# A change to a kernel

A Trainium2 kernel in raw Bass for eight cores. Each change is traced through the code before it is run; then its result is given, and at the end why.

## The inputs

The reference program's inputs, by name, type and shape, before any split over the cores:

~~~text
x: float32 [8, 128, 512]
ctx_4096: float32 [8, 128, 512]
mask_BxSxS2_bk0: bool [8, 128, 128]
L0_attn_q_codes: int32 [512, 4096]
L0_attn_q_scales: float32 [4, 4096]
L0_attn_k_codes: int32 [512, 1024]
L0_attn_k_scales: float32 [4, 1024]
L0_attn_v_codes: int32 [512, 1024]
L0_attn_v_scales: float32 [4, 1024]
L0_attn_o_codes: int32 [4096, 512]
L0_attn_o_scales: float32 [32, 512]
L0_xattn_position_bias: float32 [32, 128, 128]
L0_xattn_ln_weight: float32 [512]
L0_xattn_w_q: float32 [4096, 512]
L0_xattn_w_k: float32 [4096, 512]
L0_xattn_w_v: float32 [4096, 512]
L0_xattn_w_out: float32 [512, 4096]
L0_ffn_gate_w: float32 [8, 512]
L0_ffn_lora_A: float32 [8, 64, 512]
L0_ffn_lora_B: float32 [8, 512, 64]
L1_attn_Wq: float32 [512, 512]
L1_attn_Wk: float32 [512, 128]
L1_attn_Wv: float32 [512, 128]
L1_attn_Wo: float32 [512, 512]
L1_xattn_Wq: float32 [512, 4096]
L1_xattn_bq: float32 [4096]
L1_xattn_Wkv: float32 [512, 2048]
L1_xattn_bkv: float32 [2048]
L1_xattn_Wo: float32 [4096, 512]
L1_xattn_bo: float32 [512]
L1_ffn_weight: float32 [512, 512]
L1_ffn_bias: float32 [512]
L1_ffn_lora_A: float32 [3, 16, 512]
L1_ffn_lora_B: float32 [3, 512, 16]
L1_ffn_lora_start_indices: int32 [4]
~~~

## The kernel

This version passes the check below. Parts that the changes do not touch are left out, as marked.

~~~python
from contextlib import ExitStack
import numpy as np
import concourse.bass as bass
from concourse import mybir
F32 = mybir.dt.float32
F32R = mybir.dt.float32r
I32 = mybir.dt.int32
U8 = mybir.dt.uint8
ALU = mybir.AluOpType
ACT = mybir.ActivationFunctionType
AX = mybir.AxisListType
CORES = 8
S = 128
D = 512
KT = D // 128
NH, HD = 32, 128
G = 4
STEPS = NH // G
NKV = 8
HW1 = D // NH
E, RANK = 8, 64
ADAPTERS, AR = 3, 16
EPS = 1e-5
MASKED = -1e30
HI, LO = 0, 1
TILE = 512
BLOCK = KT * TILE
RAW_SLOTS = 5
SPLIT_SLOTS = 5
NARROW_LAG = 3
BCAST_AHEAD = 3
SELFATT, CROSS0, NARROW, CROSS1 = 0, 1, 2, 3
NORM_OF = {SELFATT: 0, CROSS0: 1, "moe": 2, NARROW: 3, CROSS1: 4, "ffn": 5}
LATE_KV = {0: "k", 1: "v"}
# ... lines 35 to 54 left out
def block_order():
    def steps(layer):
        return [block for s in range(STEPS + 2) for block in step_blocks(layer, s)]
    return ([(SELFATT, "k", 0), (SELFATT, "v", 0)] + steps(SELFATT) + [(CROSS0, "k", 1)] + steps(CROSS0)
            + [("moe", "a", 0), (CROSS1, "k", 1), ("moe", "b", 0), (NARROW, "q", 0), (CROSS1, "v", 0), (NARROW, "o", 0)]
            + steps(CROSS1) + [("ffn", "w", 0)])
ORDER = block_order()
BLOCKS = len(ORDER)
NUMBER = {block: n for n, block in enumerate(ORDER)}
CODE_NUMBER = {}
for _n, _block in enumerate(ORDER):
    if _block[0] == SELFATT:
        CODE_NUMBER[_n] = len(CODE_NUMBER)
CODE_BLOCKS = list(CODE_NUMBER)
CODE_END = max(CODE_NUMBER) + 1
SCALE_ROWS = 64
assert len(CODE_NUMBER) * KT <= 2 * SCALE_ROWS
EARLY_ROWS = [9, 13, 19, 6 * KT]
CODE_ROWS = KT * len(CODE_NUMBER)
def rows_until(n):
    if n + 1 < len(EARLY_ROWS):
        return EARLY_ROWS[n + 1]
    return KT * len([m for m in CODE_NUMBER if m <= n + BCAST_AHEAD])
def pool_tiles(n):
    return 0 if n in CODE_NUMBER else 2
POOL_TILES = [(n, t) for n in range(BLOCKS) for t in range(pool_tiles(n))]
POOL_LOW_BEFORE = [sum(pool_tiles(m) for m in range(n)) for n in range(BLOCKS + 1)]
SPLIT_BEFORE = [sum(m not in CODE_NUMBER for m in range(n)) for n in range(BLOCKS + 1)]
def as_f32(ap):
    return ap.bitcast(F32)
def nothing(*_):
    pass
def product(pe, out, stationary, moving, first, last, each=nothing, between=nothing):
    for kt in range(KT):
        each(HI, kt)
        for part in (HI, LO):
            pe.matmul(out, stationary(HI, kt), moving(part, kt), start=first and kt == 0 and part == HI, stop=False,
                      skip_group_check=True)
    between()
    for kt in range(KT):
        each(LO, kt)
        done = pe.matmul(out, stationary(LO, kt), moving(HI, kt), start=False, stop=last and kt == KT - 1,
                         skip_group_check=True)
    return done
def product_f32(pe, out, stationary, moving, first, last, each=nothing, between=nothing):
    for kt in range(KT):
        each(kt)
        if kt == KT // 2:
            between()
        done = pe.matmul(out, stationary(kt), moving(kt), start=first and kt == 0, stop=last and kt == KT - 1,
                         skip_group_check=True)
    return done
def heads4(ap):
    return ap.rearrange("p (h k) -> p h k", h=G)
def split_end(task):
    n = NUMBER[task]
    end = n + BCAST_AHEAD + 1
    beyond = SPLIT_SLOTS - BCAST_AHEAD
    return min(end + min(max(end + 1 - CODE_END, 0) // 2, beyond), BLOCKS)
class WeightStream:
    def __init__(self, nc, ctx, dram):
        self.dram = dram
        self.raw = ctx.enter_context(nc.sbuf_tensor("weights_raw", [128, RAW_SLOTS, BLOCK], F32))
        self.split = ctx.enter_context(nc.sbuf_tensor("weights_split", [128, SPLIT_SLOTS, 2, BLOCK], F32R))
        self.loaded = [[ctx.enter_context(nc.semaphore(f"block_loaded{i}_{half}")) for half in range(2)]
                       for i in range(RAW_SLOTS)]
        def sem(name):
            return ctx.enter_context(nc.semaphore(name))
        self.dequantized = sem("tile_dequantized")
# ... lines 124 to 127 left out
        self.next = {"load": 0, "high": 0, "pool": 0, "dve": 0}
    def _take(self, who, end):
        first = self.next[who]
        self.next[who] = max(first, end)
        return range(first, end)
    def raw_tiles(self, n, a, z):
        return self.raw[:, n % RAW_SLOTS, a * TILE:z * TILE]
    def split_tiles(self, n, part, a, z):
        return self.split[:, n % SPLIT_SLOTS, part, a * TILE:z * TILE]
    def wait_loaded(self, eng, n, half):
        eng.wait_ge(self.loaded[n % RAW_SLOTS][half], 16 * (n // RAW_SLOTS + 1))
    def load(self, sp, end):
        for n in self._take("load", end):
            layer, kind, i = ORDER[n]
            for half in range(2):
                a, z = KT // 2 * half, KT // 2 * (half + 1)
                old = n - RAW_SLOTS
                if old in CODE_NUMBER:
                    sp.wait_ge(self.used, old + 1)
                elif old >= 0:
                    if pool_tiles(old) > a:
                        sp.wait_ge(self.pool_low, POOL_LOW_BEFORE[old] + min(pool_tiles(old), z))
                    if pool_tiles(old) < z:
                        sp.wait_ge(self.dve_low, SPLIT_BEFORE[old] + 1)
                to = self.raw_tiles(n, a, z)
                if n in CODE_NUMBER:
                    to = to.bitcast(I32)
                sp.dma_start(to, self.dram[layer, kind][i, :, a * TILE:z * TILE]).then_inc(self.loaded[n % RAW_SLOTS][half], 16)
    def high(self, act, end, hold=0):
        half = KT // 2
        for unit in self._take("high", 2 * end - hold):
            n, h = unit // 2, unit % 2
            if n in CODE_NUMBER:
                continue
            if h == 0:
                if n >= SPLIT_SLOTS:
                    act.wait_ge(self.used, n - SPLIT_SLOTS + 1)
            self.wait_loaded(act, n, h)
            act.activation(self.split_tiles(n, HI, half * h, half * (h + 1)),
                           self.raw_tiles(n, half * h, half * (h + 1)), ACT.Copy).then_inc(self.high_done, 1)
    def low_gpsimd(self, pool, end, hold=0):
        for unit in self._take("pool", POOL_LOW_BEFORE[end] - hold):
            n, t = POOL_TILES[unit]
            pool.wait_ge(self.high_done, 2 * SPLIT_BEFORE[n] + 1 + t // 2)
            pool.tensor_tensor(self.split_tiles(n, LO, t, t + 1), self.raw_tiles(n, t, t + 1),
                               as_f32(self.split_tiles(n, HI, t, t + 1)), ALU.subtract).then_inc(self.pool_low, 1)
    def low_vector(self, dve, end):
        for n in self._take("dve", end):
            if n in CODE_NUMBER:
                continue
            a = pool_tiles(n)
            dve.wait_ge(self.high_done, 2 * SPLIT_BEFORE[n] + 2)
            dve.tensor_tensor(self.split_tiles(n, LO, a, KT), self.raw_tiles(n, a, KT),
                              as_f32(self.split_tiles(n, HI, a, KT)), ALU.subtract).then_inc(self.dve_low, 1)
    def wait_ready(self, pe, n):
        pe.wait_ge(self.pool_low, POOL_LOW_BEFORE[n + 1])
        pe.wait_ge(self.dve_low, SPLIT_BEFORE[n + 1])
    def wait_dequantized(self, pe, n, t):
        pe.wait_ge(self.dequantized, KT * CODE_NUMBER[n] + t + 1)
    def tile(self, n, t, part):
        return self.split_tiles(n, part, t, t + 1)
def decoder(nc, a, out):
    with ExitStack() as ctx:
        def sb(name, shape, dt=F32):
            return ctx.enter_context(nc.sbuf_tensor(name, shape, dt))
        def sem(name):
            return ctx.enter_context(nc.semaphore(name))
        stream = WeightStream(nc, ctx, a["blocks"])
# ... lines 196 to 206 left out
        qT, kT_step = sb("qT", [128, G, S]), sb("kT_step", [128, G, S])
# ... lines 208 to 226 left out
        head_mask = sb("head_mask", [128, 3, G, S])
# ... lines 228 to 231 left out
        small_raw = sb("small_raw", [128, KT, 2 * 128 + E + ADAPTERS * AR])
# ... lines 233 to 240 left out
        bias_o, bias_ffn = sb("bias_o", [128, D]), sb("bias_ffn", [128, D])
        (prob, key, rest, share0, share1, shares, rank_first) = (sb(n, [128, E]) for n in (
            "prob", "key", "rest", "share0", "share1", "shares", "rank_first"))
        best0, best1, neg_top, total, inverse, best_key = (sb(n, [128, 1]) for n in (
            "best0", "best1", "neg_top", "total", "inverse", "best_key"))
        hidden = direct
        narrow_k_products = masked_scores[:, 0:128], masked_scores[:, 128:256]
        n_starts = a["starts"].shape[0]
        up_w = sb("up_w", [ADAPTERS * AR, D])
        starts_i, starts_f = sb("starts_i", [128, n_starts], I32), sb("starts_f", [128, n_starts])
        batch_number = sb("batch_number", [128, 1])
        begun, begun_count = sb("begun", [128, n_starts]), sb("begun_count", [128, 1])
        adapter_number, adapter_on = sb("adapter_number", [128, ADAPTERS]), sb("adapter_on", [128, ADAPTERS])
        down, downT = sb("down", [128, ADAPTERS * AR]), probsT[0:ADAPTERS * AR, 0:S]
        banks = {n: ctx.enter_context(nc.psum_tensor(n, [128, TILE], F32)) for n in (
            "y_bank", "proj0_bank", "proj1_bank", "turn0_bank", "turn1_bank", "score_bank", "probsT_bank", "outT_bank")}
        y_bank, proj0, proj1, turn0, turn1, score0, probsT_bank, outT_bank = (b[:] for b in banks.values())
        early_rows = rows_until(NUMBER[SELFATT, "q", 1] - 1)
        def bcast_bank(r):
            free = (proj1, turn1, outT_bank, probsT_bank) if r < early_rows else (proj1, turn1)
            return free[r % len(free)]
        def bcast_before(r):
            same = [old + 1 for old in range(r) if bcast_bank(old) is bcast_bank(r)]
            return same[-1] if same else 0
        norm_banks = (turn0, score0)
        gate = probsT_bank[:, 0:E]
        def slot(layer, s):
            return s % (3 if layer == NARROW else 2)
        TAILS = ((CROSS0, STEPS - 1), (CROSS1, STEPS - 1))
        HALVES = ((0, range(G // 2)), (1, range(G // 2, G)))
        def parts(layer, s):
            return HALVES if (layer, s) in TAILS else ((1, range(G)),)
        def query_parts(layer, s):
            return HALVES if (layer, s) == (CROSS1, 0) else ((1, range(G)),)
        def cols_of(heads):
            return slice(heads.start * S, heads.stop * S)
        def is_second_half(layer, s, part):
            return (layer, s) in TAILS and part == 1
        def probs_slot(layer, s):
            return (probs[:, 0], probs[:, 1], masked_scores[:])[slot(layer, s)]
        def turned_probs(layer, s, part=1):
            if layer == NARROW and s % 2:
                return y_bank, q_tok[:]
            return turn0 if is_second_half(layer, s, part) else probsT_bank, probsT[:]
        def score_bank(layer, s, part=1):
            if layer == NARROW:
                return (score0, turn1, proj0)[slot(layer, s)]
            return turn1 if is_second_half(layer, s, part) else score0
        def query_bank(layer, s, part=1):
            return turn1 if part == 1 and len(query_parts(layer, s)) > 1 else turn0
        def attend_bank(layer, s, part=1):
            return score0 if is_second_half(layer, s, part) else outT_bank
        x_loaded, ident_loaded, context_loaded = sem("x_loaded"), sem("ident_loaded"), sem("context_loaded")
        scales_loaded = [sem(f"scales_loaded{i}") for i in range(2)]
        rope_loaded, tables_loaded, rows_loaded = sem("rope_loaded"), sem("tables_loaded"), sem("rows_loaded")
        small_loaded, causal_loaded, bias_v_loaded = sem("small_loaded"), sem("causal_loaded"), sem("bias_v_loaded")
        head_bias_loaded = [sem(f"head_bias_loaded{i}") for i in range(3)]
        stats_step, centered_ready, norm_turned = sem("norm_step"), sem("centered_ready"), sem("norm_turned")
        half_set = sem("half_set")
        mean_ready, squares_ready = sem("first_mean_ready"), sem("first_squares_ready")
        radicand_ready, factor_ready, rstd_ready = sem("radicand_ready"), sem("factor_ready"), sem("rstd_ready")
        xT_high, xT_ready = sem("xT_high"), sem("xT_ready")
        x_biased = sem("x_biased")
        scales_high, scales_ready, choice_ready = sem("scales_high"), sem("scales_ready"), sem("choice_ready")
        bcast_done = sem("scale_broadcast")
        context_high, context_ready = sem("context_high"), sem("context_ready")
        small_high, small_ready = sem("small_high"), sem("small_ready")
        mask_ready, head_mask_ready = sem("mask_ready"), sem("head_mask_ready")
        causal_ready = sem("causal_ready")
        act_read, dve_read = sem("projection_read_scalar"), sem("projection_read_vector")
        rotated, keys_rotated = sem("rotated"), sem("narrow_keys_rotated")
        q_turned, q_ready = sem("q_turned"), sem("qT_ready")
        k_turned, k_ready = sem("k_turned"), sem("kT_ready")
        scored, biased, maxed, exped = sem("scored"), sem("scores_masked"), sem("row_max"), sem("exped")
        inverted, probs_ready = sem("sum_inverted"), sem("probs_ready")
        probs_turned, probsT_ready, attended = sem("probs_turned"), sem("probsT_ready"), sem("attended")
        outT_high, outT_ready = sem("outT_high"), sem("outT_ready")
        kv1_done, kv1_ready = sem("kv1_done"), sem("kv1_ready")
        gated, gate_exped, gate_step = sem("gated"), sem("gate_exped"), sem("gate_step")
        narrow_out_ready, narrow_out_turned = sem("narrow_out_ready"), sem("narrow_out_turned")
        hidden_ready = sem("hidden_scaled")
        down_done, down_ready, down_turned, downT_ready = (sem(n) for n in (
            "down_done", "down_ready", "down_turned", "downT_ready"))
        adapter_step, numbers_set = sem("adapter_step"), sem("numbers_set")
        y_done, y_stored, out_ready = sem("y_done"), sem("y_stored"), sem("out_ready")
        tasks = [b for b in ORDER if b[1] in "qkv" and b[0] != "moe"]
        def reader(task):
            layer, kind, _ = task
            if layer in (SELFATT, NARROW):
                return "act" if kind == "v" else "dve"
            return "dve" if kind == "v" else "act"
        def bank_of(task):
            layer, kind, i = task
            if layer == NARROW or layer == SELFATT and kind == "q":
                return proj0
            if layer == SELFATT:
                return score0 if (kind, i) == ("v", 0) else y_bank
            if layer == CROSS0:
                return (proj0, proj1)[[t for t in tasks if t[0] == CROSS0].index(task) % 2]
            return proj1 if kind in "kv" and task != (CROSS1, "v", 1) else (proj0, proj1)[i % 2 if kind == "q" else 0]
# ... lines 341 to 344 left out
        def wait_read(eng, task):
            eng.wait_ge(act_read if reader(task) == "act" else dve_read, read_count[task])
        def bank_before(task):
            before = [t for t in tasks[:tasks.index(task)] if t[0] == task[0] and bank_of(t) is bank_of(task)]
            return before[-1] if before else None
        def at(layer, s, part=1):
            return STEPS * layer + s + 1 + sum(tail < (layer, s) for tail in TAILS) + is_second_half(layer, s, part)
        first_of_norm = {(SELFATT, "k", 0), (CROSS0, "q", 0), (NARROW, "q", 0), (CROSS1, "q", 0)}
        def q_turns(layer, s, part=1):
            if layer <= CROSS0:
                return STEPS * layer + s + 1
            return 2 * STEPS + 1 + (s + 1 + part if layer == CROSS1 and s == 0 else s + 2 if layer == CROSS1 else 0)
        def outs(layer, s=0, part=1):
            if layer == "moe":
                return at(CROSS0, STEPS - 1) + 1
            if layer == NARROW:
                return outs("moe") + 1
            return at(layer, s, part) - (STEPS - 2) * (layer == CROSS1)
        def lows(layer, s=0, part=1):
            return outs(layer, s, part) - STEPS
        def at_wide(layer, s, part=1):
            return at(layer, s, part) - STEPS * (layer > NARROW)
        def inversions(layer, s, part=1):
            padded = 0 if layer == SELFATT else at(*((layer, s, part) if layer == CROSS0 else TAILS[0])) - STEPS
            return at_wide(layer, s, part) + padded
        K_TURNS = {}
        for task in tasks:
            if task[1] == "k":
                K_TURNS[task] = len(K_TURNS) + 1
        NARROW_K_TURN = len(K_TURNS) + 1
        ROTATIONS = {}
        for task in [t for t in tasks if t[0] == SELFATT and t[1] in "kq"] + [(NARROW, "q", 0)]:
            ROTATIONS[task] = len(ROTATIONS) + 1
        block = ctx.enter_context(nc.Block())
        tables = [(ln_weight, "ln_weight"), (mask_bytes, "mask"), (cos1, "cos1"), (sin1, "sin1"), (kv_rows, "kv_rows"),
                  (bias_q, "bias_q"), (bias_k, "bias_k"), (up_w, "ffn_up"), (batch_number, "batch_number")]
        rows = [(bias_o, "bias_o"), (bias_ffn, "bias_ffn"), (starts_i, "starts")]
        @block.sync
        def _(sp):
            def load(end):
                stream.load(sp, end)
            sp.dma_start(ident[:], a["ident"]).then_inc(ident_loaded, 16)
            sp.dma_start(scales_raw[:, 0, :], a["scales0"][0]).then_inc(scales_loaded[0], 16)
            sp.dma_start(x[:], a["x"]).then_inc(x_loaded, 16)
            load(2)
            for to, name in ((cos0, "cos0"), (sin0, "sin0")):
                sp.dma_start(to[:], a[name]).then_inc(rope_loaded, 16)
            load(RAW_SLOTS)
            sp.dma_start(causal_raw[:], a["causal"]).then_inc(causal_loaded, 16)
            load(RAW_SLOTS + 2)
            sp.dma_start(scales_raw[:, 1, :], a["scales0"][1]).then_inc(scales_loaded[1], 16)
            load(RAW_SLOTS + 3)
            for to, name in tables:
                sp.dma_start(to[:], a[name]).then_inc(tables_loaded, 16)
            load(2 * RAW_SLOTS + 1)
            for to, name in rows:
                sp.dma_start(to[:], a[name].partition_broadcast(128)).then_inc(rows_loaded, 16)
            sp.dma_start(masked_scores[:], a["contextT"]).then_inc(context_loaded, 16)
            sp.dma_start(small_raw[:], a["small"]).then_inc(small_loaded, 16)
            for s in range(STEPS):
                load(NUMBER[CROSS0, "v", s])
                if s >= 3:
                    sp.wait_ge(biased, s - 3 + 1)
                sp.dma_start(head_mask[:, s % 3], a["position_bias"][s]).then_inc(head_bias_loaded[s % 3], 16)
                if s == 5:
                    sp.wait_ge(small_ready, 1)
                    sp.dma_start(bias_v, a["bias_v"].partition_broadcast(128)).then_inc(bias_v_loaded, 16)
            load(BLOCKS)
            for half in range(2):
                cols = slice(half * D // 2, (half + 1) * D // 2)
                sp.wait_ge(out_ready, half + 1)
                sp.dma_start(out[:, cols], x[:, cols]).then_inc(y_stored, 16)
            sp.wait_ge(y_stored, 32)
        @block.tensor
        def _(pe):
            def broadcast_row(r):
                if r % SCALE_ROWS == 0:
                    pe.wait_ge(choice_ready, 1)
                    pe.wait_ge(scales_ready, r // SCALE_ROWS + 1)
                if bcast_before(r) > 0:
                    pe.wait_ge(stream.dequantized, bcast_before(r))
                row = r % SCALE_ROWS
                pe.matmul(bcast_bank(r), row_choice[:, row:row + 1].broadcast_to([128, 128]),
                          scales[:, r // SCALE_ROWS, :], start=True, stop=True).then_inc(bcast_done, 1)
            def turn(bank, tok, last_inc, heads=range(G)):
                for h in heads:
                    last = pe.transpose(bank[:, h * 128:(h + 1) * 128], tok[:, h * 128:(h + 1) * 128], ident[:])
                last.then_inc(last_inc, 1)
            def broadcast_between(n, kt):
                if n < CODE_END:
                    first, end = rows_until(n - 1), rows_until(n)
                    for r in range(first + (end - first) * kt // 4, first + (end - first) * (kt + 1) // 4):
                        broadcast_row(r)
            def stay_busy(products):
                for _ in range(products):
                    pe.matmul(proj0, identR[:], causal4[:].rearrange("p h k -> p (h k)"), start=True, stop=True)
# ... lines 441 to 453 left out
            def wait_input(number, kt):
                if kt % 2 == 0:
                    pe.wait_ge(xT_high, 2 * number + kt // 2 + 1)
            def wait_input_low(number):
                pe.wait_ge(xT_ready, 2 * number)
            def project(task, between=nothing):
# ... lines 460 to 465 left out
                if layer == SELFATT:
                    def each_code(kt):
                        broadcast_between(n, kt)
                        if fresh:
                            wait_input(NORM_OF[layer], kt)
                        stream.wait_dequantized(pe, n, kt)
                    product_f32(pe, bank_of(task), lambda kt: xT_whole[:, kt, :], lambda kt: stream.raw_tiles(n, kt, kt + 1),
                                True, True, each_code, between).then_inc(used, 1)
                    return
                stream.wait_ready(pe, n)
                if task == (CROSS0, "k", 0):
                    pe.wait_ge(context_ready, 1)
                if task == (CROSS0, "v", 0):
                    pe.wait_ge(stream.dequantized, KT * len(CODE_NUMBER))
                src = contextT if kind in "kv" and layer in (CROSS0, CROSS1) else xT
                def each(part, kt):
                    if part == HI:
                        broadcast_between(n, kt)
                    if fresh and part == HI:
                        wait_input(NORM_OF[layer], kt)
                def before_low():
                    if fresh:
                        wait_input_low(NORM_OF[layer])
                    between()
                product(pe, bank_of(task), lambda p, kt: src[:, p, kt, :], lambda p, kt: stream.tile(n, kt, p),
                        True, True, each, before_low).then_inc(used, 1)
            def output(layer, s, between):
# ... lines 493 to 495 left out
                if layer == SELFATT:
                    def each_code(h):
                        broadcast_between(n, h)
                        if h == 0:
                            pe.wait_ge(outT_high, outs(layer, s))
                        stream.wait_dequantized(pe, n, h)
                    product_f32(pe, y_bank, lambda h: outT_whole[:, h * 128:(h + 1) * 128],
                                lambda h: stream.raw_tiles(n, h, h + 1), s == 0, s == STEPS - 1, each_code, between)\
                        .then_inc(used, 1)
                    return
                stream.wait_ready(pe, n)
                def each(part, h):
                    for half, heads in parts(layer, s):
                        if h == heads.start:
                            pe.wait_ge(*((outT_high, outs(layer, s, half)) if part == HI else (outT_ready, lows(layer, s, half))))
                product(pe, y_bank, lambda p, h: outT[:, p, h * 128:(h + 1) * 128], lambda p, h: stream.tile(n, h, p),
                        s == 0, s == STEPS - 1, each, between).then_inc(used, 1)
            def turn_probs(layer, s):
                for part, heads in parts(layer, s):
                    if layer == NARROW:
                        pe.wait_ge(exped, at(layer, s))
                    else:
                        pe.wait_ge(probs_ready, at_wide(layer, s, part))
                    turn(turned_probs(layer, s, part)[0], probs_slot(layer, s), probs_turned, heads)
# ... lines 520 to 571 left out
            def turn_q(layer, s):
                if layer == SELFATT:
                    pe.wait_ge(rotated, ROTATIONS[layer, "q", s])
                    if s == 0:
                        pe.wait_ge(k_ready, K_TURNS[layer, "k", 0])
                for part, heads in query_parts(layer, s):
                    if layer != SELFATT:
                        pe.wait_ge(act_read, read_count[layer, "q", s] - 1 + part)
                    turn(query_bank(layer, s, part), q_tok, q_turned, heads)
            def turn_k(task):
                layer, _, i = task
                if layer == SELFATT:
                    pe.wait_ge(rotated, ROTATIONS[task])
                else:
                    wait_read(pe, task)
                    if layer == CROSS1 and i > 0:
                        pe.wait_ge(k_ready, K_TURNS[task] - 1)
                turn(turn0 if layer == SELFATT else turn1, k_tok, k_turned)
            def turn_on_the_way(layer, s):
                if s <= STEPS:
                    turn_probs(layer, s - 1)
                if s < STEPS and layer != SELFATT:
                    turn_q(layer, s)
# ... lines 595 to 621 left out
            def whole_block(task, bank, stationary, first, last_of_sum, each=nothing, between=nothing):
                n = NUMBER[task]
                stream.wait_ready(pe, n)
                product(pe, bank, stationary, lambda p, kt: stream.tile(n, kt, p), first, last_of_sum, each, between)\
                    .then_inc(used, 1)
            def small_product(bank, cols, number, finished):
                product(pe, bank, lambda p, kt: xT[:, p, kt, :], lambda p, kt: small_w[:, p, kt, cols], True, True,
                        lambda part, kt: wait_input(number, kt) if part == HI else None,
                        lambda: wait_input_low(number)).then_inc(finished, 1)
# ... lines 631 to 660 left out
            def turn_narrow():
                pe.wait_ge(keys_rotated, 1)
                pe.wait_ge(k_ready, K_TURNS[CROSS1, "k", 1])
                pe.transpose(turn1[:, 0:128], k_tok[:, 0:128], ident[:]).then_inc(k_turned, 1)
                pe.wait_ge(rotated, ROTATIONS[NARROW, "q", 0])
                turn(turn0, q_tok, q_turned)
# ... lines 667 to 686 left out
            def turn_down():
                pe.wait_ge(down_ready, 1)
                pe.transpose(turn0[0:ADAPTERS * AR, 0:S], down[:], ident[:]).then_inc(down_turned, 1)
# ... lines 690 to 693 left out
        def _(act):
            def high(task, hold=0):
                stream.high(act, split_end(task), hold)
            def norm(number):
                for half in range(2):
# ... lines 699 to 708 left out
                    last.then_inc(xT_high, 1)
            def read_projection(task, to, cols=slice(0, TILE)):
                layer, kind, _ = task
                act.wait_ge(used, NUMBER[task] + 1)
                if kind == "q" or layer == SELFATT:
                    act.wait_ge(factor_ready, NORM_OF[layer] + 1)
                    act.activation(to, bank_of(task)[:, cols], ACT.Copy, scale=factor[:]).then_inc(act_read, 1)
                else:
                    act.activation(to, bank_of(task)[:, cols], ACT.Copy).then_inc(act_read, 1)
            def probs_back(layer, s):
                for part, heads in parts(layer, s):
                    act.wait_ge(probs_turned, at(layer, s, part))
                    act.activation(probsT[:, cols_of(heads)], turned_probs(layer, s, part)[0][:, cols_of(heads)], ACT.Copy)\
                       .then_inc(probsT_ready, 1)
            def exps(layer, s):
                for part, heads in parts(layer, s):
                    act.wait_ge(maxed, at(layer, s, part))
                    src = masked_scores[:] if layer == CROSS0 else score_bank(layer, s, part)
                    for h in heads:
                        sums = exp_sums[:, G * s + h:G * s + h + 1] if layer == NARROW else exp_sum[:, s % 2, h:h + 1]
                        last = act.activation(probs_slot(layer, s)[:, h * S:(h + 1) * S], src[:, h * S:(h + 1) * S], ACT.Exp,
                                              bias=neg_max[:, slot(layer, s), h:h + 1], accum_out=sums)
                    last.then_inc(exped, 1)
            def out_high(layer, s):
                for part, heads in parts(layer, s):
                    act.wait_ge(attended, at(layer, s, part))
                    to = outT_whole[:, cols_of(heads)] if layer == SELFATT else outT[:, HI, cols_of(heads)]
                    act.activation(to, attend_bank(layer, s, part)[:, cols_of(heads)], ACT.Copy)\
                       .then_inc(outT_high, 1)
            def keys_back(task):
                i = task[2]
                act.wait_ge(k_turned, K_TURNS[task])
                to = kT_all[:, G * i:G * (i + 1), :]
                if task[0] == CROSS1:
                    for h in range(G):
                        last = act.activation(to[:, h, :], turn1[:, h * S:(h + 1) * S], ACT.Identity,
                                              bias=bias_k[:, G * i + h:G * i + h + 1])
                else:
                    last = act.activation(to.rearrange("p h k -> p (h k)"), turn0, ACT.Copy)
                last.then_inc(k_ready, 1)
            def queries_back(layer, s):
                act.wait_ge(q_turned, q_turns(layer, s))
                act.activation(qT[:].rearrange("p h k -> p (h k)"), turn0, ACT.Copy).then_inc(q_ready, 1)
            def normalize(layer, s):
                act.wait_ge(inverted, inversions(layer, s))
                for h in range(G):
                    head = probs[:, s % 2, h * S:(h + 1) * S]
                    last = act.activation(head, head, ACT.Copy, scale=inv_sum[:, s % 2, h:h + 1])
                last.then_inc(probs_ready, 1)
            def read_task(task):
                layer, kind, i = task
                if kind == "k":
                    read_projection(task, k_tok[:])
                elif kind == "v":
                    read_projection(task, v_all[:, i * D:(i + 1) * D])
                else:
                    for _, heads in query_parts(layer, i):
                        read_projection(task, q_tok[:, cols_of(heads)], cols_of(heads))
            def attention(layer):
                for s in range(STEPS + 2):
# ... lines 769 to 813 left out
                    if layer == SELFATT and s == 6:
                        act.wait_ge(small_loaded, 16)
                        act.activation(small_w[:, HI], small_raw[:], ACT.Copy).then_inc(small_high, 1)
            def scales_high_part(stack):
                act.wait_ge(scales_loaded[stack], 16)
                act.activation(scales[:, stack, :], scales_raw[:, stack, :], ACT.Copy).then_inc(scales_high, 1)
# ... lines 820 to 865 left out
            high((NARROW, "o", 0))
            norm(NORM_OF[CROSS1])
            attention(CROSS1)
            norm(NORM_OF["ffn"])
            act.wait_ge(down_turned, 1)
            act.activation(downT, turn0[0:ADAPTERS * AR, 0:S], ACT.Copy).then_inc(downT_ready, 1)
        @block.vector
        def _(dve):
            steps_done = {stats_step: 0, gate_step: 0, adapter_step: 0}
            def chain(instruction, on):
                steps_done[on] += 1
                instruction.then_inc(on, 1)
                dve.wait_ge(on, steps_done[on])
            def dequantize(rows):
                for r in rows:
                    n, kt = CODE_BLOCKS[r // KT], r % KT
                    if kt % 2 == 0:
                        stream.wait_loaded(dve, n, kt // 2)
                    dve.wait_ge(bcast_done, r + 1)
                    raw = stream.raw_tiles(n, kt, kt + 1)
                    dve.scalar_tensor_tensor(raw, raw.bitcast(I32), 8.0, bcast_bank(r), ALU.subtract, ALU.mult)\
                       .then_inc(stream.dequantized, 1)
            def rows_during(task):
                return range(rows_until(NUMBER[task] - 1), rows_until(NUMBER[task]))
            def low(task, hold=0):
                stream.low_vector(dve, split_end(task) - hold)
            def add_y(last_block):
                dve.wait_ge(used, NUMBER[last_block] + 1)
                chain(dve.scalar_tensor_tensor(x[:], y_bank, 1.0, x[:], ALU.mult, ALU.add, accum_out=row_sum[:]), stats_step)
            def norm(number, between=nothing, before_low=nothing):
                for half in range(2) if number != NORM_OF[SELFATT] else ():
                    cols = slice(half * D // 2, (half + 1) * D // 2)
                    dve.scalar_tensor_tensor(centered[:, cols], row_sum[:].broadcast_to([128, D // 2]), -1.0 / D, x[:, cols],
                                             ALU.mult, ALU.add).then_inc(centered_ready, 1)
                between()
                rms = number == NORM_OF[CROSS0]
                def low_parts():
                    for half in range(2):
                        dve.wait_ge(xT_high, 2 * number + half + 1)
# ... lines 905 to 954 left out
            def rotate_narrow(bank, n, table, to_direct, to_crossed, counted):
                w = HW1
                src = bank.rearrange("p (h o d) -> p h o d", o=2, d=w // 2)
                to = to_crossed.rearrange("p (h o d) -> p h o d", o=2, d=w // 2)
                dve.scalar_tensor_tensor(to_direct.rearrange("p (h d) -> p h d", d=w),
                                         bank.rearrange("p (h d) -> p h d", d=w), factor[:],
                                         cos1[:, table, :].unsqueeze(1).broadcast_to([128, n, w]), ALU.mult, ALU.mult)
                for o in range(2):
                    sine = sin1[:, table, o * w // 2:(o + 1) * w // 2]
                    last = dve.scalar_tensor_tensor(to[:, :, o, :], src[:, :, 1 - o, :], factor[:],
                                                    sine.unsqueeze(1).broadcast_to([128, n, w // 2]), ALU.mult, ALU.mult)
                last.then_inc(counted, 1)
            def out_low(layer, s):
                for part, heads in parts(layer, s):
                    dve.wait_ge(outT_high, outs(layer, s, part))
                    cols = cols_of(heads)
                    dve.tensor_tensor(outT[:, LO, cols], attend_bank(layer, s, part)[:, cols], as_f32(outT[:, HI, cols]),
                                      ALU.subtract).then_inc(outT_ready, 1)
            def turned_low(layer):
                dve.wait_ge(outT_high, outs(layer))
                dve.tensor_tensor(outT[:, LO, :], turn0, as_f32(outT[:, HI, :]), ALU.subtract).then_inc(outT_ready, 1)
            def row_max(layer, s):
                for part, heads in parts(layer, s):
                    dve.wait_ge(scored, at(layer, s, part))
                    some = slice(heads.start, heads.stop)
                    scores = heads4(score_bank(layer, s, part))[:, some]
                    if layer == CROSS0:
                        masked = heads4(masked_scores[:])[:, some]
                        dve.wait_ge(head_mask_ready, s + 1)
                        dve.tensor_tensor(masked, scores, head_mask[:, s % 3, some], ALU.add).then_inc(biased, 1)
                        dve.wait_ge(biased, at(layer, s, part) - STEPS)
                        scores = masked
                    dve.tensor_reduce(neg_max[:, slot(layer, s), some], scores, AX.X, ALU.max, negate=True).then_inc(maxed, 1)
            def invert(layer, s, part=1, heads=range(G)):
                dve.wait_ge(exped, at(layer, s, part))
                inv = inv_sum[:, s % 2, heads.start:heads.stop]
                dve.reciprocal(inv, exp_sum[:, s % 2, heads.start:heads.stop]).then_inc(inverted, 1)
                if layer == CROSS0:
                    dve.wait_ge(inverted, inversions(layer, s, part) - 1)
                    dve.tensor_scalar(inv, inv, row_any[:], None, ALU.mult).then_inc(inverted, 1)
            def normalize(layer, s):
                for part, heads in parts(layer, s):
                    invert(layer, s, part, heads)
                    dve.wait_ge(inverted, inversions(layer, s, part))
                    p = heads4(probs_slot(layer, s))[:, heads.start:heads.stop]
                    inv = inv_sum[:, s % 2, heads.start:heads.stop]
                    dve.tensor_tensor(p, p, inv.unsqueeze(2).broadcast_to([128, len(heads), S]), ALU.mult)\
                       .then_inc(probs_ready, 1)
# ... lines 1003 to 1022 left out
            def keys_of_step(s):
                dve.wait_ge(k_turned, K_TURNS[CROSS0, "k", s])
                dve.tensor_copy(kT_step[:].rearrange("p h k -> p (h k)"), turn1).then_inc(k_ready, 1)
            def cross_attention_step(layer, s):
                if 0 < s < STEPS and layer == CROSS0:
# ... lines 1028 to 1040 left out
                if s < STEPS and layer == CROSS1:
                    for part, heads in query_parts(layer, s):
# ... lines 1043 to 1045 left out
                        dve.scalar_tensor_tensor(qT[:, some], heads4(query_bank(layer, s, part))[:, some], HD ** -0.5,
                                                 bias.unsqueeze(2).broadcast_to([128, len(heads), S]),
                                                 ALU.mult, ALU.add).then_inc(q_ready, 1)
                    low((layer, "q", s))
                if (CROSS1, "v", 1) in step_blocks(layer, s):
# ... lines 1051 to 1067 left out
            def values_of_step(s):
                dve.wait_ge(used, NUMBER[CROSS0, "v", s] + 1)
                dve.tensor_copy(v_step[:, s % 2], bank_of((CROSS0, "v", s))).then_inc(dve_read, 1)
            def choose_adapter():
                dve.wait_ge(rows_loaded, 16 * len(rows))
                chain(dve.tensor_copy(starts_f[:], starts_i[:]), adapter_step)
                chain(dve.tensor_tensor(begun[:], batch_number[:].broadcast_to([128, n_starts]), starts_f[:], ALU.is_ge),
                      adapter_step)
                chain(dve.tensor_reduce(begun_count[:], begun[:], AX.X, ALU.add), adapter_step)
                chain(dve.tensor_tensor(adapter_on[:], begun_count[:].broadcast_to([128, ADAPTERS]), adapter_number[:],
                                        ALU.is_equal), adapter_step)
            def values_back(i):
                dve.wait_ge(used, NUMBER[CROSS1, "v", i] + 1)
                dve.wait_ge(bias_v_loaded, 16)
                dve.tensor_tensor(v_all[:, i * D:(i + 1) * D], bank_of((CROSS1, "v", i)),
                                  bias_v[:, i * D:(i + 1) * D], ALU.add).then_inc(dve_read, 1)
            dve.wait_ge(ident_loaded, 16)
            dve.tensor_tensor(row_choice[:], ident[:, 0:64], ident[:, 64:128], ALU.add).then_inc(choice_ready, 1)
            def scales_low(stack):
                dve.wait_ge(scales_high, stack + 1)
                dve.tensor_tensor(scales[64:128, stack, :], scales_raw[64:128, stack, :],
                                  as_f32(scales[64:128, stack, :]), ALU.subtract).then_inc(scales_ready, 1)
            scales_low(0)
            dve.wait_ge(x_loaded, 16)
# ... lines 1092 to 1097 left out
            for s in range(STEPS + 2):
# ... lines 1099 to 1101 left out
                if s == 4:
                    dve.wait_ge(tables_loaded, 16 * len(tables))
                    dve.tensor_scalar(pad_add[:], mask_bytes[:], 1.0, -MASKED, ALU.subtract, ALU.mult)
                    dve.tensor_reduce(row_any[:], mask_bytes[:], AX.X, ALU.max).then_inc(mask_ready, 1)
# ... lines 1106 to 1127 left out
            for left, best, share in ((prob, best0, share0), (rest, best1, share1)):
                chain(dve.tensor_reduce(best[:], left[:], AX.X, ALU.max), gate_step)
                if left is rest:
                    dve.tensor_scalar(total[:], best0[:], best1[:], std[:], ALU.add, ALU.mult).then_inc(gate_step, 1)
                    steps_done[gate_step] += 1
                chain(dve.scalar_tensor_tensor(key[:], left[:], best[:], rank_first[:], ALU.is_equal, ALU.mult), gate_step)
# ... lines 1134 to 1161 left out
            for half in range(2):
                some = slice(half * G, (half + 1) * G)
                dve.tensor_tensor(kT_heads[:, some], turn1[:, 0:128].unsqueeze(1).broadcast_to([128, G, S]),
                                  kv_rows[:, some].unsqueeze(2).broadcast_to([128, G, S]), ALU.mult).then_inc(kv1_ready, 1)
            for s in range(STEPS + NARROW_LAG - 1):
                if s < STEPS:
# ... lines 1168 to 1183 left out
            dve.tensor_tensor(hidden[:].rearrange("p (h d) -> p h d", d=HW1), outT_bank.rearrange("p (h d) -> p h d", d=HW1),
                              inv_sums[:].unsqueeze(2).broadcast_to([128, NH, HW1]), ALU.mult).then_inc(narrow_out_ready, 1)
            turned_low(NARROW)
            add_y((NARROW, "o", 0))
# ... lines 1188 to 1206 left out
        def _(pool):
            def low(task, hold=0):
                stream.low_gpsimd(pool, split_end(task), hold)
            def add_rotated(task, to):
                pool.wait_ge(dve_read, read_count[task])
                pool.tensor_tensor(to[:], direct[:], crossed[:], ALU.add).then_inc(rotated, 1)
            def mask_heads(s):
                pool.wait_ge(head_bias_loaded[s % 3], 16 * (s // 3 + 1))
                pool.tensor_tensor(head_mask[:, s % 3], head_mask[:, s % 3],
                                   pad_add[:].unsqueeze(1).broadcast_to([128, G, S]), ALU.add)\
                    .then_inc(head_mask_ready, 1)
            def norm(number):
                if number == NORM_OF[SELFATT]:
                    pool.wait_ge(squares_ready, 1)
                    pool.tensor_scalar(var_eps[:], sum_squares[:], 1.0 / D, EPS, ALU.mult, ALU.add).then_inc(radicand_ready, 1)
                pool.wait_ge(radicand_ready, number + 1)
                rms = number == NORM_OF[CROSS0]
                if rms:
                    pool.tensor_tensor(factor[:], radicand[:], minus_half[:], ALU.pow).then_inc(factor_ready, 1)
                pool.tensor_tensor(rstd[:] if rms else factor[:], var_eps[:], minus_half[:], ALU.pow)\
                    .then_inc(rstd_ready if rms else factor_ready, 1)
            def add_bias(number, bias):
                pool.wait_ge(radicand_ready, number + 1)
                pool.tensor_tensor(x[:], x[:], bias[:], ALU.add).then_inc(x_biased, 1)
# ... lines 1231 to 1271 left out
            norm(NORM_OF[CROSS1])
            pool.wait_ge(rows_loaded, 16 * len(rows))
            add_bias(NORM_OF[CROSS1], bias_o)
            low((NARROW, "o", 0))
# ... lines 1276 to 1280 left out
def tables():
    f = np.float32
    def signed(sin):
        return np.concatenate([-sin, sin], axis=1)
# ... lines 1285 to 1287 left out
    cos0, sin0 = np.tile(np.cos(angle), (1, 2)), signed(np.sin(angle))
# ... lines 1289 to 1296 left out
    cos1, sin1 = np.tile(np.cos(phase), (1, 2)), signed(np.sin(phase))
    def query_and_key(table, width):
        return np.stack([table * f(width ** -0.5), table], axis=1).astype(f)
# ... lines 1300 to 1303 left out
def columns(w):
    n = w.shape[1] // TILE
    return np.ascontiguousarray(w.reshape(KT, 128, n, TILE).transpose(2, 1, 0, 3).reshape(n, 128, BLOCK))
def rows(w):
    n = w.shape[0] // TILE
    return np.ascontiguousarray(w.reshape(n, KT, 128, TILE).transpose(0, 2, 1, 3).reshape(n, 128, BLOCK))
def layout(t):
    c = np.ascontiguousarray
    def rotary(w):
        return w.reshape(w.shape[0], -1, HD // 2, 2).transpose(0, 1, 3, 2).reshape(w.shape[0], -1)
# ... lines 1314 to 1336 left out
    def whole(w):
        return w.reshape(KT, 128, -1).transpose(1, 0, 2)
# ... lines 1339 to 1350 left out
def batch_layout(t, b):
    c = np.ascontiguousarray
    return {"x": c(t["x"][b]),
            "contextT": c(t["ctx_4096"][b].T.reshape(KT, 128, S).transpose(1, 0, 2).reshape(128, KT * S)),
            "mask": c(t["mask_BxSxS2_bk0"][b]), "batch_number": np.full((128, 1), b, np.float32)}
def build_program(block_shapes, shapes):
    nc = bass.Bass("TRN2", target_bir_lowering=False)
    handles = {name: nc.dram_tensor(f"in_{name}", shape, dt, kind="ExternalInput").ap() for name, (shape, dt) in shapes.items()}
    handles["blocks"] = {key: nc.dram_tensor(f"weights_{key[0]}_{key[1]}", shape, dt, kind="ExternalInput").ap()
                         for key, (shape, dt) in block_shapes.items()}
    out = nc.dram_tensor("out_x", (S, D), F32, kind="ExternalOutput").ap()
    decoder(nc, handles, out)
    return nc
def named(arrays):
    return {f"in_{name}": v for name, v in arrays.items()}
def kernel(**inputs):
    from concourse.bass_utils import run_bass_kernel_spmd
    t = {name: np.asarray(v) for name, v in inputs.items()}
    blocks, shared = layout(t)
    own = [batch_layout(t, b) for b in range(CORES)]
    nc = build_program({k: (v.shape, mybir.dt.from_np(v.dtype)) for k, v in blocks.items()},
                       {k: (v.shape, mybir.dt.from_np(v.dtype)) for k, v in (shared | own[0]).items()})
    weights = {f"weights_{layer}_{kind}": v for (layer, kind), v in blocks.items()}
    r = run_bass_kernel_spmd(nc, [weights | named(shared | own[b]) for b in range(CORES)], core_ids=list(range(CORES)))
    return np.stack([r.results[b]["out_x"] for b in range(CORES)])
~~~

## The check

Each version is built for the chip and then run in the instruction-level simulator with its race detector on. The run must end, and the outputs must be finite and agree with the reference within bounds. A version can fail by a data race, a semaphore race, a deadlock, NaN or inf, wrong values, a read of memory that it has not written, or a refusal by the build. The simulator fills memory that was never written with NaN and refuses most reads of bytes that still belong to an earlier tile. The race detector takes semaphore waits and drains, with what follows from them, as order. Queue order serves between TensorE's matmuls and transposes, except in the row-tile case below; on another engine it does not order a compute instruction's write after an earlier compute instruction's read, whatever the distance. It also counts as data races, when nothing orders them, two engines on one PSUM bank and 32-partition quadrant, reads included; two matmuls from different row tiles of one tiling mode into one bank and quadrant; and two Pool instructions in which different Q7 cores both read or both write the same 16 partitions, the cores being counted from each operand's start partition. A wait on an engine's compute instruction covers its earlier compute instructions. Most reads of SBUF or PSUM bytes last written under another tensor's name are refused, padding included.

## Change 1, to the kernel above

~~~diff
--- before.py
+++ after.py
@@ -70,7 +70,8 @@
 SCALE_ROWS = 64
 assert len(CODE_NUMBER) * KT <= 2 * SCALE_ROWS
 EARLY_ROWS = [9, 13, 19, 6 * KT]
-CODE_ROWS = KT * len(CODE_NUMBER)
+SPREAD_BY_DMA = [r for r in range(EARLY_ROWS[-1], KT * len(CODE_NUMBER)) if r % 2]
+SPREAD_BY_PE = [r for r in range(KT * len(CODE_NUMBER)) if r not in SPREAD_BY_DMA]
 def rows_until(n):
     if n + 1 < len(EARLY_ROWS):
         return EARLY_ROWS[n + 1]
@@ -258,10 +259,12 @@
         early_rows = rows_until(NUMBER[SELFATT, "q", 1] - 1)
         def bcast_bank(r):
             free = (proj1, turn1, outT_bank, probsT_bank) if r < early_rows else (proj1, turn1)
-            return free[r % len(free)]
+            return free[SPREAD_BY_PE.index(r) % len(free)]
         def bcast_before(r):
-            same = [old + 1 for old in range(r) if bcast_bank(old) is bcast_bank(r)]
+            same = [old + 1 for old in SPREAD_BY_PE if old < r and bcast_bank(old) is bcast_bank(r)]
             return same[-1] if same else 0
+        spread_rows = [kT_step[:].rearrange("p h k -> p (h k)"), head_mask[:, 2].rearrange("p h k -> p (h k)"),
+                       bias_o[:], bias_ffn[:]]
         norm_banks = (turn0, score0)
         gate = probsT_bank[:, 0:E]
         def slot(layer, s):
@@ -303,6 +306,7 @@
         x_biased = sem("x_biased")
         scales_high, scales_ready, choice_ready = sem("scales_high"), sem("scales_ready"), sem("choice_ready")
         bcast_done = sem("scale_broadcast")
+        spread_loaded = [sem(f"scale_row_loaded{i}") for i in range(len(spread_rows))]
         context_high, context_ready = sem("context_high"), sem("context_ready")
         small_high, small_ready = sem("small_high"), sem("small_ready")
         mask_ready, head_mask_ready = sem("mask_ready"), sem("head_mask_ready")
@@ -382,7 +386,15 @@
         @block.sync
         def _(sp):
             def load(end):
-                stream.load(sp, end)
+                for n in range(stream.next["load"], end):
+                    for i, r in enumerate(SPREAD_BY_DMA):
+                        if CODE_BLOCKS[r // KT] == n:
+                            if i >= len(spread_rows):
+                                sp.wait_ge(stream.dequantized, SPREAD_BY_DMA[i - len(spread_rows)] + 1)
+                            row = a["scales0"][r // SCALE_ROWS, r % SCALE_ROWS]
+                            sp.dma_start(spread_rows[i % len(spread_rows)], row.partition_broadcast(128))\
+                              .then_inc(spread_loaded[i % len(spread_rows)], 16)
+                    stream.load(sp, n + 1)
             sp.dma_start(ident[:], a["ident"]).then_inc(ident_loaded, 16)
             sp.dma_start(scales_raw[:, 0, :], a["scales0"][0]).then_inc(scales_loaded[0], 16)
             sp.dma_start(x[:], a["x"]).then_inc(x_loaded, 16)
@@ -397,14 +409,18 @@
             for to, name in tables:
                 sp.dma_start(to[:], a[name]).then_inc(tables_loaded, 16)
             load(2 * RAW_SLOTS + 1)
-            for to, name in rows:
-                sp.dma_start(to[:], a[name].partition_broadcast(128)).then_inc(rows_loaded, 16)
             sp.dma_start(masked_scores[:], a["contextT"]).then_inc(context_loaded, 16)
             sp.dma_start(small_raw[:], a["small"]).then_inc(small_loaded, 16)
             for s in range(STEPS):
                 load(NUMBER[CROSS0, "v", s])
+                if s == 1:
+                    sp.wait_ge(stream.dequantized, KT * len(CODE_NUMBER))
+                    for to, name in rows:
+                        sp.dma_start(to[:], a[name].partition_broadcast(128)).then_inc(rows_loaded, 16)
                 if s >= 3:
                     sp.wait_ge(biased, s - 3 + 1)
+                if s == 2:
+                    sp.wait_ge(stream.dequantized, KT * len(CODE_NUMBER))
                 sp.dma_start(head_mask[:, s % 3], a["position_bias"][s]).then_inc(head_bias_loaded[s % 3], 16)
                 if s == 5:
                     sp.wait_ge(small_ready, 1)
@@ -418,6 +434,8 @@
         @block.tensor
         def _(pe):
             def broadcast_row(r):
+                if r in SPREAD_BY_DMA:
+                    return
                 if r % SCALE_ROWS == 0:
                     pe.wait_ge(choice_ready, 1)
                     pe.wait_ge(scales_ready, r // SCALE_ROWS + 1)
@@ -881,9 +899,15 @@
                     n, kt = CODE_BLOCKS[r // KT], r % KT
                     if kt % 2 == 0:
                         stream.wait_loaded(dve, n, kt // 2)
-                    dve.wait_ge(bcast_done, r + 1)
+                    if r in SPREAD_BY_DMA:
+                        i = SPREAD_BY_DMA.index(r)
+                        dve.wait_ge(spread_loaded[i % len(spread_rows)], 16 * (i // len(spread_rows) + 1))
+                        row = spread_rows[i % len(spread_rows)]
+                    else:
+                        dve.wait_ge(bcast_done, SPREAD_BY_PE.index(r) + 1)
+                        row = bcast_bank(r)
                     raw = stream.raw_tiles(n, kt, kt + 1)
-                    dve.scalar_tensor_tensor(raw, raw.bitcast(I32), 8.0, bcast_bank(r), ALU.subtract, ALU.mult)\
+                    dve.scalar_tensor_tensor(raw, raw.bitcast(I32), 8.0, row, ALU.subtract, ALU.mult)\
                        .then_inc(stream.dequantized, 1)
             def rows_during(task):
                 return range(rows_until(NUMBER[task] - 1), rows_until(NUMBER[task]))
~~~

### Trace

**Step 1. The diff in order.**
- Constants: `CODE_ROWS` removed; `SPREAD_BY_DMA` (odd rows from 24) and `SPREAD_BY_PE` (the rest) added.
- `bcast_bank` indexes by position in `SPREAD_BY_PE`; `bcast_before` runs over the rows of `SPREAD_BY_PE`. `spread_rows`: four [128, 512] F32 SBUF views of `kT_step`, `head_mask[:, 2]`, `bias_o`, `bias_ffn`.
- Four semaphores `spread_loaded`.
- SP `load`: per-block loop that adds broadcast DMAs from `scales0`.
- SP: `rows` loads moved to s == 1 of the CROSS0 loop behind `dequantized`; a wait added at s == 2 before the `head_mask` load.
- PE `broadcast_row`: returns for DMA rows.
- DVE `dequantize`: the scale comes from `spread_rows` or from the PE bank.

**Step 2. The row counts.** The printed parts do not give the full block list (`step_blocks` is left out). The assertion bounds the rows R at 128, and R is a multiple of 4. With two k, two v, eight q and eight o blocks, R would be 80, used here as an illustration. DMA rows are then 25, 27, ..., 79, which is 28 rows. PE rows are 0..23 and 24, 26, ..., 78, which is 52 rows. Position 24 is row 24, position 25 is row 26, and the last, 51, is row 78.

**Step 3. Is a scale set-up wait skipped?** `broadcast_row` waits for `scales_ready` when `r % SCALE_ROWS == 0`, at r = 0 and 64. Both are even and stay with PE, so the early return removes neither wait.

**Step 4. Is the DMA row the right value?** PE takes column `row` of `ident[:, 0:64] + ident[:, 64:128]`, so it adds partitions row and row + 64. The first is the rounded scale, the second `scales_raw[64:128]` minus the rounded value held there. That sum reproduces a scale only when both halves carry the same raw numbers. `a["scales0"][r // 64, r % 64]` takes the first half's raw row: row 25 gives [0, 25], row 79 gives [1, 15]. Its 512 values fill a [128, 512] destination. The construction of `scales0` is in a left-out part of `layout`, but the passing arithmetic fixes this layout.

**Step 5. PE banks.** Rows below 24 keep their positions. Row 24 takes position 24, proj1 under either divisor; row 26 takes position 25, turn1. Row 28 returns to proj1, and `bcast_before(28)` is 25: row 24 has been read. Row 78 takes turn1 after row 74, waiting for 75. `bcast_before` compares actual banks, so the change from four banks to two is covered too. `bcast_done` rises once per PE row in order; DVE waits for position + 1, so row 26 waits for 26 and row 78 for 52. No stale count remains there.

**Step 6. Do later users of these banks meet an unread row?** The last turn1 row was 79 and is now 78; the last proj1 row was 78 and is now 76. Any wait on `dequantized` that released those banks releases them with a smaller last row now. `(CROSS0, "v", 0)` still waits for the whole count.

**Step 7. DMA slots.** i = 0, 1, 2, 3 are rows 25, 27, 29, 31, in `kT_step`, `head_mask[:, 2]`, `bias_o`, `bias_ffn`. i = 4 (row 33) reuses `kT_step` after `dequantized` >= 26, so after the read for row 25. i = 27 (row 79) uses slot 3 after row 71: `dequantized` >= 72. DVE waits 16 for i = 0, 32 for i = 4, and 112 for i = 27. Each semaphore has one DMA in flight, because the next is issued only after DVE passed the previous wait and finished reading. The partial-completion hazard of a shared semaphore in the Trainium skill's DMA page is thus avoided.

**Step 8. Can SP and DVE wait on each other?** Block 8 carries i = 4, 5 and waits for `dequantized` 26 and 28, which are in block 6, already loaded. Block 10 waits for 34 and 36, in block 8. In general code block c waits for block c - 2, whose weights and scales were issued earlier on SP. DVE dequantizes three blocks ahead: block 8 during task 5, which does not need block 10. At the last block, rows 77 and 79 wait for rows 69 and 71. `scales_raw[:, 1]` is issued after block 6, whose DMA rows have no reuse wait, and the tables follow block 7. Context and small follow block 10 and now need `dequantized` 36, an early count. No cycle appears in printed lines.

**Step 9. Is the operand legal?** `scalar_tensor_tensor` now has two SBUF inputs, `raw` and `row`, both starting at partition 0. The quadrant rule of the Trainium skill's VectorE page is met. Shapes are [128, 512], and the in-place output matches its input element by element.

**Step 10. Reuse of `kT_step`.** The first printed writer is `keys_of_step`, on DVE. It waits `k_turned`; PE's turn follows `act_read`, which follows `used` of a CROSS0 block. PE is past the self-attention products by then, and their `wait_dequantized` waits reach the final tile. If block order puts a CROSS0 key before the last o block, could the copy precede a row? The copied keys are of step s in the CROSS0 steps, and `project` waits for the full count at `(CROSS0, "v", 0)`. The exact call of the first keys is left out; the printed order places steps(CROSS0) after steps(SELFATT).

**Step 11. Reuse of `head_mask[:, 2]`.** The position-bias DMA at s = 2 waits for all rows. Slots 0 and 1 are not in `spread_rows`, and s = 5 has passed the same wait on SP. Pool's `mask_heads(2)` waits for `head_bias_loaded[2]`, so it sees the new bytes.

**Step 12. `bias_o`, `bias_ffn`, `starts_i`.** At s = 1 SP waits for all rows and then issues three DMAs, 48 on `rows_loaded`. Pool's printed wait is 48 before `add_bias(NORM_OF[CROSS1], bias_o)`. No printed reader of their loaded values touches them before a wait for 48. `choose_adapter` on DVE also waits for 48; were it called before the last dequantization, DVE and SP would wait on each other. Its call is in left-out lines, so it stays an open risk and no finding.

**Step 13. `CODE_ROWS`.** No printed line reads it; the printed waits use `KT * len(CODE_NUMBER)`. A left-out reader cannot be excluded.

**Step 14. Weighing.** The riskiest new access is the DMA overwriting a scale row that DVE reads, closed by `sp.wait_ge(stream.dequantized, SPREAD_BY_DMA[i - len(spread_rows)] + 1)`. The final reuses are closed by full-count waits or by chains through `used`. What remains is the unseen position of `choose_adapter`, which could give a deadlock. The forecast is that the version passes.

Verdict before the run: it passes the check (chance of passing: 77 in 100).

### Result

The version passed the check. It also gave the right result on a Trainium2 chip.

## Why change 1 passed

A near version failed with a data race:

~~~text
RaceCondition: Single-core race (core 0)
WRITE(small_raw) without proper synchronization with prior op WRITE(small_raw) that updates scale_row_loaded2 to 32, but this WRITE only waited on scale_row_loaded2 >= 16. Both are SDMA packets (numbered per (queue, engine) ring, over the whole run, in the order their producers registered them): prior is packets on HWDGE queue of SP (qSPDynamicHW) engines 0,1,2,3,4,5,6,7,8,9,10,11,12,13,14,15 (#40 on engine 0); current is packets on HWDGE queue of SP (qSPDynamicHW) engines 0,1,2,3,4,5,6,7,8,9,10,11,12,13,14,15 (#52 on engine 0): same ring (engine 0), but no packet from #40 up to (not including [cut]
[cut]
~~~

From that version to this one:

~~~diff
--- before.py
+++ after.py
@@ -265,5 +265,5 @@
             return same[-1] if same else 0
         spread_rows = [kT_step[:].rearrange("p h k -> p (h k)"), head_mask[:, 2].rearrange("p h k -> p (h k)"),
-                       *(small_raw[:].rearrange("p k c -> p (k c)")[:, i * TILE:(i + 1) * TILE] for i in range(2))]
+                       bias_o[:], bias_ffn[:]]
         norm_banks = (turn0, score0)
         gate = probsT_bank[:, 0:E]
@@ -410,12 +410,16 @@
                 sp.dma_start(to[:], a[name]).then_inc(tables_loaded, 16)
             load(2 * RAW_SLOTS + 1)
-            for to, name in rows:
-                sp.dma_start(to[:], a[name].partition_broadcast(128)).then_inc(rows_loaded, 16)
             sp.dma_start(masked_scores[:], a["contextT"]).then_inc(context_loaded, 16)
             sp.dma_start(small_raw[:], a["small"]).then_inc(small_loaded, 16)
             for s in range(STEPS):
                 load(NUMBER[CROSS0, "v", s])
+                if s == 1:
+                    sp.wait_ge(stream.dequantized, KT * len(CODE_NUMBER))
+                    for to, name in rows:
+                        sp.dma_start(to[:], a[name].partition_broadcast(128)).then_inc(rows_loaded, 16)
                 if s >= 3:
                     sp.wait_ge(biased, s - 3 + 1)
+                if s == 2:
+                    sp.wait_ge(stream.dequantized, KT * len(CODE_NUMBER))
                 sp.dma_start(head_mask[:, s % 3], a["position_bias"][s]).then_inc(head_bias_loaded[s % 3], 16)
                 if s == 5:
~~~

The easiest place to break was the last use of a borrowed scale buffer, when its ordinary tensor is loaded.

In the near version, slots 2 and 3 lay in `small_raw`. After `load(2 * RAW_SLOTS + 1)`, SP issued the `small_raw` load with no wait of its own. SP's highest wait on `dequantized` had been 36, for row 43; the `used` wait for block 10 that followed covers only the finished product of block 5, not row 37. By then DVE had taken row 29, so it had waited for 16 on `scale_row_loaded2`. It had not necessarily waited for 32, the broadcast of row 37. The message gives exactly "updates scale_row_loaded2 to 32" and "only waited on scale_row_loaded2 >= 16". The current write is the `small_raw` load: the next broadcast into slot 2, row 45, waits for `dequantized` >= 38 and so for 32, and the slot 3 broadcasts write other bytes. The packet numbers agree: counting SP's DMAs in code order from 0, the broadcast of row 37 is #40 and the `small_raw` load is #52.

This version puts those slots in `bias_o` and `bias_ffn` and issues their loads at s == 1, behind `sp.wait_ge(stream.dequantized, KT * len(CODE_NUMBER))`. The full count means that DVE has waited for every broadcast and read every row. `head_mask[:, 2]` gets its own load after the same count. Between scale rows, the wait for `SPREAD_BY_DMA[i - len(spread_rows)] + 1` does the same work. The rule comes from the code and the message, and the Trainium skill's DMA page agrees: one queue does not order two DMA writes to the same bytes, so the issuer must know that the first one has landed before it issues the second, here through `dequantized`, which DVE raises after waiting for the first one's full count.

The trace in hindsight. Step 12 decides the case: it closes the load over `bias_o` and `bias_ffn` with the full-count wait at s == 1. Step 14 names the row-to-row reuse as riskiest, while the near run broke at the final reuse, which step 12 had closed. The recount agrees: 28 DMA rows and 52 PE rows for the illustrative 80, and counts 26, 34, 36, 72, 112. Step 2's total, step 4's scale layout, step 5's bank for row 28 (it needs `early_rows`) and step 10's first key call rest on left-out lines. The pass settles for this build that `choose_adapter` causes no deadlock and that no executed line needs `CODE_ROWS`.

To carry over. When a DMA stream borrows a buffer that is loaded later under its own use, check that this later load waits until the last borrowed transfer has landed and been read, even if both are issued on the same queue.
